# A change to a kernel

A Trainium2 kernel in raw Bass. Each change is traced through the code before it is run; then its result is given, and at the end why.

## The inputs

The reference program's inputs, by name, type and shape:

~~~text
L0_attn_x: float32 [4, 2048, 256]
L0_attn_Wq_down: float32 [256, 1024]
L0_attn_Wk_down: float32 [256, 1024]
L0_attn_Wv_down: float32 [256, 1024]
L0_attn_Wq_up_c: float32 [64, 8]
L0_attn_Wq_up_e: float32 [64, 8]
L0_attn_Wk_up_c: float32 [64, 8]
L0_attn_Wk_up_e: float32 [64, 8]
L0_attn_Wv_up: float32 [64, 16]
L0_attn_Wc: float32 [256, 256]
L0_ffn_W_fc: float32 [1024, 256]
L0_ffn_ln_w: float32 [1024]
L0_ffn_ln_b: float32 [1024]
L0_ffn_W_proj: float32 [256, 1024]
~~~

## The kernel

This version passes the check below. Parts that the changes do not touch are left out, as marked.

~~~python
import concourse.bass as bass
from concourse import mybir
from contextlib import ExitStack
fp32 = mybir.dt.float32
fp16 = mybir.dt.float16
bf16 = mybir.dt.bfloat16
ALU = mybir.AluOpType
ACT = mybir.ActivationFunctionType
AX = mybir.AxisListType
P = 128
B, T, C = 4, 2048, 256
H, L, DH = 16, 64, 16
HID = 1024
CC = C // P
HC = HID // P
CH = 512
NCH = B * T // CH
SUB = CH // P
TC = T // CH
G = 4
NQ = B * H // G
QB = H // G
PARTS = 3
LN_EPS = 1e-5
W_EPS = 1e-6
def grant(eng, *credits):
    for sem, value in credits:
        eng.nop().then_inc(sem, value)
class Steps:
    def __init__(self, eng, sem, per):
        self.eng, self.sem, self.per, self.n, self.base = eng, sem, per, 0, 0
    def start(self, turn):
        self.base, self.n = turn * self.per, 0
    def done(self, instruction):
        self.n += 1
        instruction.then_inc(self.sem, 1)
    def wait(self):
        self.eng.wait_ge(self.sem, self.base + self.n)
    def end(self):
        assert self.n == self.per, (self.n, self.per)
def wait_apart(eng, spare, sem, count, past, value):
    if not isinstance(count, int):
        count = eng.snap(count)
    eng.reg_mov(spare, count)
    eng.wait_ge(past, value)
    eng.wait_ge(sem, count)
def make_weights(nc, io, w):
    with ExitStack() as ctx:
        def sb(name, shape, dt=fp32):
            return ctx.enter_context(nc.sbuf_tensor(name, shape, dt))
        def sem(name):
            return ctx.enter_context(nc.semaphore(name))
# ... lines 53 to 73 left out
        tp = [ctx.enter_context(nc.psum_tensor(f"wp_t{i}", [P, CH], fp32)) for i in range(2)]
        fo = [ctx.enter_context(nc.psum_tensor(f"wp_f{i}", [P, CH], fp32)) for i in range(2)]
        th = [ctx.enter_context(nc.psum_tensor(f"wp_h{i}", [P, 1024], fp16)) for i in range(2)]
        sm = ctx.enter_context(nc.psum_tensor("wp_s", [P, CH], fp32))
# ... lines 78 to 120 left out
        def _(pool):
            pool.memset(w["ident"][:, :], 0.0).then_inc(s_pool, 1)
            pool.memset(idh[:, :], 0.0).then_inc(s_pool, 1)
            pool.wait_ge(s_pool, 2)
            for m in (w["ident"], idh):
                pool.affine_select(out=m[:, :], in_=m[:, :], compare_op=ALU.not_equal, fill=1.0, base=0,
                                   pattern=[[-1, P]], channel_multiplier=1).then_inc(s_const, 1)
            pool.memset(ones[:, :], 1.0).then_inc(s_const, 1)
            pool.memset(w["mhalf"][:, :], -0.5).then_inc(s_const, 1)
            pool.memset(w["mean_col"][:, :], 1.0 / HID).then_inc(s_const, 1)
            pool.wait_ge(s_wmax, 1)
            pool.partition_all_reduce(w["wall"][:, :], wmax[:, :], P, bass.bass_isa.ReduceOp.max).then_inc(s_wall, 1)
# ... lines 133 to 239 left out
            def transpose_fc():
                pe.wait_ge(s_ter, 2)
                for cc in range(CC):
                    for hc in range(HC):
                        i = pe.transpose(th[cc][:, hc * P:(hc + 1) * P], fter[:, hc, cc * P:(cc + 1) * P], idh[:, :])
                    i.then_inc(s_th, 1)
            def transpose_proj():
                pv = pter[:, :, :].rearrange("p a (q k) -> p a k q", k=HC)
                for n in range(2):
                    pe.wait_ge(s_thr, n + 1)
                    for k in range(4):
                        for oc in range(2):
                            i = pe.transpose(th[n][:, k * C + oc * P:k * C + (oc + 1) * P], pv[:, oc, 4 * n + k, :], idh[:, :])
                    i.then_inc(s_th, 1)
# ... lines 254 to 264 left out
def project_and_feed_forward(nc, io, w, scr):
    with ExitStack() as ctx:
        def sb(name, shape, dt=fp32):
            return ctx.enter_context(nc.sbuf_tensor(name, shape, dt))
        def sem(name):
            return ctx.enter_context(nc.semaphore(name))
# ... lines 271 to 297 left out
        R = sb("R", [P, SUB, C])
        bank = [ctx.enter_context(nc.psum_tensor(f"bank{i}", [P, CH], fp32)) for i in range(8)]
# ... lines 300 to 334 left out
        STORES = 2 * 3 * PARTS
# ... lines 336 to 344 left out
                def store_part(m, tile):
                    sp.wait_ge(part_ready, ch * 4 + 2 * m + tile + 1)
                    rows = [(0, P, 0, 8)] if tile == 0 else [(0, 64, 8, 4), (64, 64, 12, 4)]
                    for a in range(PARTS):
                        for p0, n, e0, ne in rows:
                            dst = qk_v[m][a, bass.ds(b, 1), :, e0:e0 + ne, bass.ds(t * CH, CH)]
                            sp.dma_start(dst, part[2 * m + tile][p0:p0 + n, a, :]).then_inc(part_stored, 16)
# ... lines 352 to 375 left out
            def rsqrt(out, in_):
                return pool.tensor_tensor(out=out[:, :], in0=in_[:, :], in1=w["mhalf"][:, :], op=ALU.pow)
            def add_constant(par, loaded):
                pool.wait_ge(x_loaded[par], loaded)
                pool.tensor_tensor(out=xc[par][:, :, :], in0=X[par][:, :, :],
                                   in1=w["CB"][:, None, :].to_broadcast([P, SUB, C]), op=ALU.add).then_inc(xc_ready, 1)
# ... lines 382 to 403 left out
                    rsqrt(frs, fve).then_inc(frs_ready, 1)
                    me.end()
        @block.vector
        def _(dve):
            me = Steps(dve, steps, 19)
            spare = dve.alloc_register("spare_of_dve")
            def stats(x, loaded, count):
                dve.wait_ge(loaded, count)
                for s in range(SUB):
                    i = dve.bn_stats(st6[:, s, :], x[:, s, :])
                me.done(i)
                wait_apart(dve, spare, steps, me.base + me.n, x_loaded[0], 16)
                for s in range(SUB):
                    i = dve.bn_aggr(mv[:, s, :], st6[:, s, :])
                me.done(i)
                me.wait()
                dve.tensor_scalar(ve[:, :], mv[:, :, 1], LN_EPS, None, ALU.add).then_inc(stats_ready, 1)
            def normalise(x, count):
                dve.wait_ge(rstd_ready, count)
                me.done(dve.scalar_tensor_tensor(out=nmr[:, :], in0=mv[:, :, 0], scalar=-1.0, in1=rstd[:, :],
                                                 op0=ALU.mult, op1=ALU.mult))
                me.wait()
                for s in range(SUB):
                    i = dve.tensor_scalar(xn[:, s, :], x[:, s, :], rstd[:, s:s + 1], nmr[:, s:s + 1],
                                          ALU.mult, ALU.add)
                i.then_inc(xn_ready, 1)
            def low_x(turn):
                dve.wait_ge(xT_ready, turn * (2 * CC) + 2 * CC)
                dve.tensor_tensor(out=xl[:, :, :], in0=xT[:, :, :], in1=xh[:, :, :], op=ALU.subtract)\
                    .then_inc(xl_ready, 1)
            def low_g(ch, hc):
                dve.wait_ge(gh_ready, ch * HC + hc + 1)
                dve.scalar_tensor_tensor(out=gl[:, hc, :], in0=g[:, hc, 0, :], scalar=w["lnw"][:, hc:hc + 1],
                                         in1=gh[:, hc, :], op0=ALU.mult, op1=ALU.subtract).then_inc(gl_ready, 1)
            def split_rest(dst, rest):
                me.done(dve.tensor_copy(dst[:, 1, :], rest[:, :]))
                me.wait()
                return dve.tensor_tensor(out=dst[:, 2, :], in0=rest[:, :], in1=dst[:, 1, :], op=ALU.subtract)
            def read_plain(m, ch):
                dve.wait_ge(part_stored, ch * (16 * STORES) + 16)
                dve.wait_ge(high_ready, ch * 2 + m + 1)
                dve.tensor_tensor(out=plain_rest[:, :], in0=bank[2 * m][:, :], in1=part[2 * m][:, 0, :], op=ALU.subtract)\
                    .then_inc(qk_read, 1)
            def split_plain(m, ch):
                dve.wait_ge(qk_read, ch * 4 + 2 * m + 1)
                split_rest(part[2 * m], plain_rest).then_inc(part_ready, 1)
            def read_rotated(m, ch, t):
                src = bank[2 * m + 1]
                dve.wait_ge(qk_ready, ch * 4 + 2 * m + 2)
                dve.tensor_tensor(out=rope[:, :], in0=src[:, :], in1=w["cos"][:, t], op=ALU.mult)
                for p0 in (0, 64):
                    i = dve.tensor_tensor(out=rot[64 - p0:128 - p0, :], in0=src[p0:p0 + 64, :],
                                          in1=w["sin"][p0:p0 + 64, t], op=ALU.mult)
                i.then_inc(qk_read, 1)
            def split_rotated(m, ch):
                dst = part[2 * m + 1]
                dve.wait_ge(qk_read, ch * 4 + 2 * m + 2)
                me.done(dve.tensor_tensor(out=rope[:, :], in0=rope[:, :], in1=rot[:, :], op=ALU.add))
                me.wait()
                me.done(dve.tensor_copy(dst[:, 0, :], rope[:, :]))
                me.wait()
                me.done(dve.tensor_tensor(out=rest[:, :], in0=rope[:, :], in1=dst[:, 0, :], op=ALU.subtract))
                me.wait()
                split_rest(dst, rest).then_inc(part_ready, 1)
            dve.memset(xn[:, 0, 0:1], 0.0).then_inc(ffn_read, 4)
            stats(X[0], x_loaded[0], 16)
            normalise(X[0], 1)
            low_x(0)
            first = me.n
            with dve.Fori(0, NCH // 2) as i2:
                for par in range(2):
                    ch = i2 * 2 + par
                    me.start(ch)
                    me.base = me.base + first
                    t = bass.ds((ch % TC) * CH, CH)
                    for hc in range(2):
                        low_g(ch, hc)
                    stats(X[1 - par], x_loaded[1 - par], i2 * 16 + 16 + 16 * par)
                    for hc in range(2, 5):
                        low_g(ch, hc)
                    dve.wait_ge(xT_in_psum, ch * 2 + 2)
                    normalise(X[1 - par], ch + 2)
                    low_g(ch, 5)
                    read_plain(0, ch)
                    split_plain(0, ch)
                    low_g(ch, 6)
                    low_g(ch, 7)
                    read_rotated(0, ch, t)
                    split_rotated(0, ch)
                    read_plain(1, ch)
                    read_rotated(1, ch, t)
                    low_x(ch + 1)
                    split_plain(1, ch)
                    split_rotated(1, ch)
                    for s in range(SUB):
                        dve.wait_ge(ffn_ready, ch * 4 + s + 1)
                        me.done(dve.tensor_copy(fst[:, s, :], bank[s][:, C:C + 2]))
                        me.wait()
                        dve.scalar_tensor_tensor(out=ft[:, s, :], in0=w["NB"][:, :], scalar=fst[:, s, 0:1],
                                                 in1=bank[s][:, 0:C], op0=ALU.mult, op1=ALU.add).then_inc(ffn_read, 1)
                    me.done(dve.tensor_tensor(out=fmm[:, :], in0=fst[:, :, 0], in1=fst[:, :, 0], op=ALU.mult))
                    me.wait()
                    dve.scalar_tensor_tensor(out=fve[:, :], in0=fst[:, :, 1], scalar=LN_EPS, in1=fmm[:, :],
                                             op0=ALU.add, op1=ALU.subtract).then_inc(fvar_ready, 1)
                    dve.wait_ge(frs_ready, ch + 1)
                    me.done(dve.tensor_scalar(frw[:, :], frs[:, :], w["wmax"][:, 0:1], None, ALU.mult))
                    me.wait()
                    dve.wait_ge(ffn_read, ch * 4 + 8)
                    dve.wait_ge(xc_ready, ch + 1)
                    dve.wait_ge(R_stored, ch * 16 + 16)
                    for s in range(SUB):
                        i = dve.scalar_tensor_tensor(out=R[:, s, :], in0=ft[:, s, :], scalar=frw[:, s:s + 1],
                                                     in1=xc[par][:, s, :], op0=ALU.mult, op1=ALU.add)
                    i.then_inc(R_ready, 1)
                    me.end()
        @block.scalar
        def _(act):
            def xT_evac(turn):
                for cc in range(CC):
                    act.wait_ge(xT_in_psum, turn * 2 + cc + 1)
                    act.activation(xh[:, cc, :], bank[4 + cc][:, :], ACT.Copy).then_inc(xT_ready, 1)
                    act.activation(xT[:, cc, :], bank[4 + cc][:, :], ACT.Copy).then_inc(xT_ready, 1)
            def high(m, ch):
                act.wait_ge(part_stored, ch * (16 * STORES) + 16)
                act.wait_ge(qk_ready, ch * 4 + 2 * m + 1)
                act.activation(part[2 * m][:, 0, :], bank[2 * m][:, :], ACT.Copy).then_inc(high_ready, 1)
            xT_evac(0)
            with act.Fori(0, NCH) as ch:
                for hc in range(HC + 1):
                    if hc < HC:
                        act.wait_ge(h_ready, ch * HC + hc + 1)
                        act.activation(g[:, hc, 0, :], hidden_bank[hc % 4][:, :], ACT.Gelu).then_inc(h_read, 1)
                    if hc:
                        act.wait_ge(h_read, ch * HC + hc + 4)
                        act.activation(gh[:, hc - 1, :], g[:, hc - 1, 0, :], ACT.Copy, scale=w["lnw"][:, hc - 1:hc])\
                            .then_inc(gh_ready, 1)
                        act.activation(g[:, hc - 1, 1, :], g[:, hc - 1, 0, :], ACT.Square).then_inc(g2_ready, 1)
                    if hc == 6:
                        high(0, ch)
                high(1, ch)
                act.wait_ge(v_stored, ch * (16 * QB) + 16)
                for k in range(2):
                    act.wait_ge(v_ready, ch * 2 + k + 1)
                    act.activation(Vs[:, 2 * k:2 * k + 2, :], bank[4 + k][:, :].rearrange("p (s c) -> p s c", s=2),
                                   ACT.Copy).then_inc(v_read, 1)
                xT_evac(ch + 1)
        @block.tensor
        def _(pe):
            def transposes(turn):
                pe.wait_ge(xn_ready, turn + 1)
                for cc in range(CC):
                    for s in range(SUB):
                        i = pe.transpose(bank[4 + cc][:, s * P:(s + 1) * P], xn[:, s, cc * P:(cc + 1) * P], w["ident"][:, :])
                    i.then_inc(xT_in_psum, 1)
            def down_projection(ch, s):
                pe.wait_ge(qk_read, ch * 4 + s + 1)
                for hc in range(HC):
                    for k, x in enumerate((gh, gl)):
                        pe.matmul(bank[s][:, 0:C], lhsT=x[:, hc, s * P:(s + 1) * P], rhs=w["WP"][:, hc, :],
                                  start=hc + k == 0, stop=hc + k == HC)
            def hidden_means(s):
                for k in range(2):
                    i = pe.matmul(bank[s][:, C + k:C + k + 1], lhsT=gsum[:, k, s * P:(s + 1) * P], rhs=w["mean_col"][:, :],
                                  start=True, stop=True)
                i.then_inc(ffn_ready, 1)
            pe.matmul(bank[6][:, 0:1], lhsT=w["ident"][:, :], rhs=w["ident"][:, 0:1], start=True, stop=True)\
                .then_inc(h_read, 4)
            transposes(0)
            with pe.Fori(0, NCH) as ch:
                pe.wait_ge(xl_ready, ch + 1)
                for hc in range(HC):
                    pe.wait_ge(h_read, ch * HC + hc + 1)
                    for k, (cc, x) in enumerate(((0, xh), (1, xh), (0, xl), (1, xl))):
                        i = pe.matmul(hidden_bank[hc % 4][:, :], lhsT=w["WF"][:, cc, hc * P:(hc + 1) * P], rhs=x[:, cc, :],
                                      start=k == 0, stop=k == 3)
                    i.then_inc(h_ready, 1)
                for t in range(4):
                    pe.wait_ge(ffn_read, ch * 4 + t + 1)
                    for cc in range(CC):
                        i = pe.matmul(bank[t][:, :], lhsT=w["WQK"][:, cc, t * P:(t + 1) * P], rhs=xT[:, cc, :],
                                      start=cc == 0, stop=cc == CC - 1)
                    i.then_inc(qk_ready, 1)
                pe.wait_ge(h_read, (ch + 1) * HC + 4)
                for k in range(2):
                    for a in range(2):
                        s = 2 * k + a
                        for cc in range(CC):
                            i = pe.matmul(bank[4 + k][:, a * C:(a + 1) * C], lhsT=xT[:, cc, s * P:(s + 1) * P],
                                          rhs=w["WV"][:, cc, :], start=cc == 0, stop=cc == CC - 1)
                    i.then_inc(v_ready, 1)
                pe.wait_ge(gl_ready, ch * HC + HC)
                down_projection(ch, 0)
                down_projection(ch, 1)
                pe.wait_ge(v_read, ch * 2 + 2)
                transposes(ch + 1)
                down_projection(ch, 2)
                down_projection(ch, 3)
                pe.wait_ge(gsum_ready, ch + 1)
                for s in range(SUB):
                    hidden_means(s)
ST, SM, PT = 2, 3, 6
SLOTS = 3
UNITS = sum(2 * G * (c + 1) for c in range(TC))
PAIRS = UNITS // 2
DIAG = 2 * SUB * TC
BLOCKS = [(h, t, k) for h in range(G) for t in range(T // P) for k in range(t // SUB + 1)]
NB = len(BLOCKS)
QROWS = (0, 0, 0, 1, 1, 2)
KROWS = (0, 1, 2, 0, 1, 0)
KD = len(QROWS) * DH
LAG = 2
ORDER = [(c, j, CH - P * max(0, j - SUB * c)) for c in range(TC) for j in range(SUB * (c + 1))]
def block_width(g):
    h, t, k = BLOCKS[g]
    return P * (t % SUB + 1) if k == t // SUB else CH
def plan_blocks():
    steps = []
    for n in range(PAIRS + LAG):
        if n < PAIRS:
            steps += [2 * ORDER[n][2]] * 2
        if n >= LAG:
            steps += [4 * ORDER[n - LAG][2]]
    total = sum(steps)
    work = [block_width(g) + 64 for g in range(NB)]
    plan, done, seen, g = [], 0, 0, 0
    for columns in steps:
        seen += columns
        share = min(1.0, seen / (SPREAD * total)) * sum(work)
        now = []
        while g < NB and done + work[g] / 2 <= share:
            now.append(g)
            done += work[g]
            g += 1
        plan.append(now)
    assert g == NB
    return plan
SPREAD = 0.94
TRANSPOSE = PAIRS - 2
PLAN = plan_blocks()
LOADS = 2 * len(QROWS)
def load_qk(sp, scr, quad, q, k, loaded):
    b, hq = quad // QB, quad % QB
    for name, dst, rows in (("Q", q, QROWS), ("K", k, KROWS)):
        for r, a in enumerate(rows):
            src = scr[name].rearrange("a b (q h e) t -> a b q e h t", h=G, e=DH)[a]
            if isinstance(quad, int):
                src = src[b, hq]
            else:
                src = src[bass.ds(b, 1), bass.ds(hq, 1), :, :, :].rearrange("b q e h t -> (b q e) h t")
            sp.dma_start(dst[r * DH:(r + 1) * DH, :, :], src).then_inc(loaded, 16)
def attention(nc, w, scr):
    with ExitStack() as ctx:
        def sb(name, shape, dt=fp32):
            return ctx.enter_context(nc.sbuf_tensor(name, shape, dt))
        def sem(name):
            return ctx.enter_context(nc.semaphore(name))
        Q = [w["Q0"]] + [sb(f"Q{i}", [KD + 2, G, T], bf16) for i in range(1, SLOTS)]
        K = [w["K0"]] + [sb(f"K{i}", [KD + 2, G, T], bf16) for i in range(1, SLOTS)]
        Vr = sb("V_raw", [P, T // P, G * DH])
        V = [sb(f"V{i}", [P, T // P, G, 2 * DH]) for i in range(SLOTS)]
        prob = [sb(f"prob{i}", [P, 2, CH]) for i in range(PT)]
        Y = sb("Y", [P, T])
        pm = sb("pm", [P, G, T // P, TC])
        ones = sb("ones_b", [P, 2 * G * T // P], bf16)
        m = sb("m", [P, P])
        mh = sb("mh", [G * T // P, P], bf16)
        ml = sb("ml", [G * T // P, P], bf16)
        mask = sb("mask", [P, CH], bf16)
        st = [ctx.enter_context(nc.psum_tensor(f"st{i}", [P, 2, CH], fp32)) for i in range(ST)]
        sm = [ctx.enter_context(nc.psum_tensor(f"sm{i}", [P, CH], fp32)) for i in range(SM)]
        pv = ctx.enter_context(nc.psum_tensor("pv", [P, CH], fp32))
        consts = sem("consts")
        pool_steps = sem("pool_steps")
        qk_loaded = [w["qk_loaded0"]] + [sem(f"qk_loaded{i}") for i in range(1, SLOTS)]
        ones_made = sem("ones_made")
        ones_placed = sem("ones_placed")
        v_loaded = sem("v_loaded")
        v_placed = sem("v_placed")
        st_ready = sem("st_ready")
        exp_done = sem("exp_done")
        masked = sem("masked")
        pair_used = sem("pair_used")
        pv_read = sem("pv_read")
        y_stored = sem("y_stored")
        sm_ready = sem("sm_ready")
        sm_read = sem("sm_read")
        m_ready = sem("m_ready")
        mrow_hi = sem("mrow_hi")
        m_loaded = sem("m_loaded")
        block = ctx.enter_context(nc.Block())
        YS = 2 * G
        order = ORDER
        diag = [j >= SUB * c for c, j, _ in order]
        def quads(eng, body):
            with eng.Fori(0, NQ // SLOTS) as it:
                for k in range(SLOTS):
                    body(it * SLOTS + k, k, False)
            body(NQ - 1, (NQ - 1) % SLOTS, True)
        @block.sync
        def _(sp):
            def load_v(quad):
                src = scr["V"].rearrange("n (j p) d -> n p j d", p=P)
                src = src[quad] if isinstance(quad, int) else \
                    src[bass.ds(quad, 1), :, :, :].rearrange("n p j d -> (n p) j d")
                sp.dma_start(Vr[:, :, :], src).then_inc(v_loaded, 16)
            def load_m(slot, count):
                sp.wait_ge(sm_read, count * (NB + 1) + SM)
                for r, src in enumerate((mh, ml)):
                    sp.dma_start(Q[slot][KD + r:KD + r + 1, :, :],
                                 src[:, :]).then_inc(m_loaded, 16)
            def body(quad, slot, last):
                if not last:
                    sp.wait_ge(pair_used, quad * PAIRS + PT // 2)
                    nxt = (slot + 2) % SLOTS
                    load_qk(sp, scr, (quad + 2) % NQ, Q[nxt], K[nxt], qk_loaded[nxt])
                    sp.wait_ge(v_placed, quad + 1)
                    load_v(quad + 1)
                    load_m((slot + 1) % SLOTS, quad + 2)
                sp.wait_ge(pv_read, quad * TC + TC + 1)
                for h in range(G):
                    row = quad * (G * DH) + h * DH
                    sp.dma_start(scr["Y"][bass.ds(row, DH), :], Y[2 * DH * h:2 * DH * h + DH, :]).then_inc(y_stored, 16)
                    sp.dma_start(scr["L"][bass.ds(quad * G + h, 1), :],
                                 Y[2 * DH * h + DH:2 * DH * h + DH + 1, :]).then_inc(y_stored, 16)
            grant(sp, (pv_read, 1), (y_stored, 16))
            load_v(0)
            sp.wait_ge(ones_made, 1)
            for s in range(SLOTS):
                sp.dma_start(K[s][KD:KD + 2, :, :], ones[:, :]).then_inc(ones_placed, 16)
            load_qk(sp, scr, 1, Q[1], K[1], qk_loaded[1])
            load_m(0, 1)
            quads(sp, body)
            sp.wait_ge(y_stored, 16 + 16 * YS * NQ)
            for s in range(SLOTS):
                sp.wait_ge(qk_loaded[s], 16 * LOADS * len([n for n in range(NQ + 1) if n % SLOTS == s]))
        @block.gpsimd
        def _(pool):
            spare = pool.alloc_register("spare_of_pool")
            pool.memset(ones[:, :], 1.0).then_inc(ones_made, 1)
            pool.memset(mask[:, :], 0.0).then_inc(pool_steps, 1)
            pool.wait_ge(pool_steps, 1)
            pool.affine_select(out=mask[:, CH - P:], in_=mask[:, CH - P:], compare_op=ALU.is_ge, fill=-1e30, base=0,
                               pattern=[[-1, P]], channel_multiplier=1).then_inc(consts, 1)
            def place_v(quad, slot):
                wait_apart(pool, spare, v_loaded, quad * 16 + 16, pool_steps, 1)
                pool.tensor_copy(V[slot][:, :, :, 0:DH], Vr[:, :, :].rearrange("p j (h d) -> p j h d", h=G))\
                    .then_inc(v_placed, 1)
            def body(quad, slot, last):
                d = 0
                for n, (c, j, width) in enumerate(order):
                    if n == 4 and not last:
                        place_v(quad + 1, (slot + 1) % SLOTS)
                    if not diag[n]:
                        continue
                    for u in (2 * n, 2 * n + 1):
                        x = prob[(slot * UNITS + u) % PT][:, :, 0:P]
                        wait_apart(pool, spare, exp_done, quad * UNITS + (u + 1 + ST), pool_steps, 1)
                        pool.affine_select(out=x, in_=x, compare_op=ALU.is_ge, fill=0.0, base=0,
                                           pattern=[[0, 2], [1, P]], channel_multiplier=-1).then_inc(masked, 1)
                        d += 1
                assert d == DIAG
            for s in range(SLOTS):
                pool.memset(V[s][:, :, :, DH:2 * DH], 1.0)
            place_v(0, 0)
            quads(pool, body)
        @block.scalar
        def _(act):
            def body(quad, slot, last):
                def evac(c):
                    ends = sum(x[0] <= c for x in order)
                    act.wait_ge(pair_used, quad * PAIRS + ends + PT // 2)
                    if c == 0:
                        act.wait_ge(y_stored, quad * (16 * YS) + 16)
                    act.activation(Y[:, c * CH:(c + 1) * CH], pv[:, :], ACT.Copy).then_inc(pv_read, 1)
                for n, (c, j, width) in enumerate(order):
                    act.wait_ge(pair_used, quad * PAIRS + n + 1)
                    for u in (2 * n, 2 * n + 1):
                        act.wait_ge(st_ready, quad * UNITS + u + 1)
                        act.activation(prob[(slot * UNITS + u) % PT][:, :, 0:width], st[u % ST][:, :, 0:width], ACT.Exp)\
                            .then_inc(exp_done, 1)
                    if n >= LAG and order[n - LAG][0] != order[n - LAG + 1][0]:
                        evac(order[n - LAG][0])
                evac(TC - 1)
            quads(act, body)
        @block.vector
        def _(dve):
            spare = dve.alloc_register("spare_of_dve_a")
            def block_max(g, base, ring):
                h, t, k = BLOCKS[g]
                width = P * (t % SUB + 1) if k == t // SUB else CH
                x = sm[(ring + g) % SM][:, 0:width]
                if k == t // SUB:
                    wait_apart(dve, spare, sm_ready, base + g + 1, consts, 1)
                    dve.tensor_tensor_reduce(x, x, mask[:, CH - width:], 1.0, -3e38, ALU.add, ALU.max,
                                             pm[:, h, t, k:k + 1]).then_inc(sm_read, 1)
                else:
                    dve.wait_ge(sm_ready, base + g + 1)
                    dve.tensor_reduce(out=pm[:, h, t, k:k + 1], in_=x, axis=AX.X, op=ALU.max).then_inc(sm_read, 1)
            def row_max(quad, base, ring):
                dve.wait_ge(sm_read, base + NB + SM)
                dve.tensor_reduce(out=m[:, 0:G * T // P], in_=pm[:, :, :, :].rearrange("p h t k -> p (h t) k"), axis=AX.X, op=ALU.max)\
                    .then_inc(m_ready, 1)
                x = sm[(ring + NB) % SM][0:G * T // P, 0:P]
                dve.wait_ge(sm_ready, base + NB + 1)
                if not isinstance(quad, int):
                    dve.wait_ge(m_loaded, quad * 32)
                dve.tensor_scalar(mh[:, :], x, -1.0, None, ALU.mult).then_inc(mrow_hi, 1)
                dve.wait_ge(mrow_hi, quad + 1)
                dve.scalar_tensor_tensor(out=ml[:, :], in0=x, scalar=-1.0, in1=mh[:, :], op0=ALU.mult, op1=ALU.subtract)\
                    .then_inc(sm_read, 1)
            def maxima(quad, slot):
                base, ring = quad * (NB + 1), slot * (NB + 1)
                for g in range(NB):
                    block_max(g, base, ring)
                row_max(quad, base, ring)
            dve.memset(m[:, :], 0.0)
            dve.memset(pm[:, :, :, :], -3e38).then_inc(sm_read, SM)
            maxima(0, 0)
            def body(quad, slot, last):
                if not last:
                    maxima(quad + 1, (slot + 1) % SLOTS)
            quads(dve, body)
        @block.tensor
        def _(pe):
            def scores_for_max(g, quad, slot):
                h, t, k = BLOCKS[g]
                width = block_width(g)
                dst = sm[(slot * (NB + 1) + g) % SM]
                pe.wait_ge(sm_read, quad * (NB + 1) + g + 1)
                pe.matmul(dst[:, 0:width], lhsT=Q[slot][0:KD, h, t * P:(t + 1) * P],
                          rhs=K[slot][0:KD, h, k * CH:k * CH + width], start=True, stop=True).then_inc(sm_ready, 1)
            def transpose_m(quad, slot):
                pe.wait_ge(sm_read, quad * (NB + 1) + NB + 1)
                pe.wait_ge(m_ready, quad + 1)
                pe.transpose(sm[(slot * (NB + 1) + NB) % SM][:, 0:P], m[:, :], w["ident"][:, :])\
                    .then_inc(sm_ready, 1)
            def scores(quad, slot, u):
                c, j, width = order[u // 2]
                pe.wait_ge(exp_done, quad * UNITS + u + 1)
                for a in range(2):
                    h = 2 * (u % 2) + a
                    i = pe.matmul(st[u % ST][:, a, 0:width], lhsT=K[slot][:, h, j * P:(j + 1) * P],
                                  rhs=Q[slot][:, h, (c + 1) * CH - width:(c + 1) * CH], start=True, stop=True)
                i.then_inc(st_ready, 1)
            def weighted_sums(quad, slot, n):
# ... lines 849 to 853 left out
                else:
                    pe.wait_ge(exp_done, quad * UNITS + 2 * n + 2 + ST)
                for h in range(G):
                    i = pe.matmul(pv[2 * DH * h:2 * DH * (h + 1), CH - width:CH], lhsT=V[slot][:, j, h, :],
                                  rhs=prob[(slot * UNITS + 2 * n + h // 2) % PT][:, h % 2, 0:width],
                                  start=j == 0, stop=j == SUB * (c + 1) - 1, tile_position=(0, 2 * DH * h))
                    if h == G - 1:
                        i.then_inc(pair_used, 1)
            pe.matmul(pv[:, 0:1], lhsT=w["ident"][:, :], rhs=w["ident"][:, 0:1], start=True, stop=True).then_inc(exp_done, ST)
            pe.matmul(pv[:, 0:1], lhsT=w["ident"][:, :], rhs=w["ident"][:, 0:1], start=True, stop=True).then_inc(pair_used, PT // 2)
            pe.wait_ge(qk_loaded[0], 16 * LOADS)
            for g in range(NB):
# ... lines 866 to 868 left out
            def body(quad, slot, last):
# ... lines 870 to 876 left out
                def next_blocks():
                    for g in () if last else next(plan):
                        scores_for_max(g, quad + 1, nxt)
                for n in range(PAIRS + LAG):
                    for u in (2 * n, 2 * n + 1) if n < PAIRS else ():
                        scores(quad, slot, u)
                        next_blocks()
                    if not last and n == TRANSPOSE:
                        transpose_m(quad + 1, nxt)
                    if n >= LAG:
                        weighted_sums(quad, slot, n - LAG)
                        next_blocks()
            quads(pe, body)
BUFS = 4
def project_out(nc, io, w, scr):
    with ExitStack() as ctx:
        def sb(name, shape, dt=fp32):
            return ctx.enter_context(nc.sbuf_tensor(name, shape, dt))
        def sem(name):
            return ctx.enter_context(nc.semaphore(name))
        Wc = sb("Wc", [P, CC, C])
        ones = sb("ones16", [H, CC, H // CC, DH])
        E = sb("E", [H, CC, H // CC, DH])
        Y = [sb(f"Yt{i}", [P, CC, CH]) for i in range(BUFS)]
# ... lines 901 to 903 left out
        R = [sb(f"Rt{i}", [P, SUB, C]) for i in range(BUFS)]
        out = [sb(f"out{i}", [P, SUB, C]) for i in range(BUFS)]
        pr = [ctx.enter_context(nc.psum_tensor(f"pr{i}", [P, CH], fp32)) for i in range(4)]
        po = [ctx.enter_context(nc.psum_tensor(f"po{i}", [P, 2, C], fp32)) for i in range(4)]
# ... lines 908 to 921 left out
        def chunks(eng, body):
            with eng.Fori(0, NCH // BUFS) as turn:
                for k in range(BUFS):
                    body(turn, turn * BUFS + k, k)
        @block.sync
        def _(sp):
            grant(sp, (added, 2 * BUFS), *((s, 16) for s in out_stored))
            def body(b, ch, t):
                sp.wait_ge(added, ch * 2 + 2)
                sp.dma_start(sums[t][:, None, :], L_v[bass.ds(b, 1), t, :, :].rearrange("b h q -> h b q"))\
                    .then_inc(in_loaded[t], 16)
                sp.dma_start(Y[t][:, None, :, :], Y_v[bass.ds(b, 1), t, :, :, :].rearrange("b p a q -> p b a q"))\
                    .then_inc(in_loaded[t], 16)
                sp.dma_start(R[t][:, None, :, :], R_v[bass.ds(ch, 1), :, :, :].rearrange("n p s c -> p n s c"))\
                    .then_inc(in_loaded[t], 16)
            chunks(sp, body)
        @block.gpsimd
        def _(pool):
            pool.memset(ones[:, :, :, :], 1.0).then_inc(e_ready, 1)
            pool.wait_ge(e_ready, 1)
            pool.affine_select(out=E[:, :, :, :], in_=ones[:, :, :, :], compare_op=ALU.is_equal, fill=0.0, base=0,
                               pattern=[[-(H // CC), CC], [-1, H // CC], [0, DH]], channel_multiplier=1).then_inc(e_ready, 1)
        @block.vector
        def _(dve):
            def invert(turn, k):
                dve.wait_ge(in_loaded[k], turn * 48 + 48)
                dve.reciprocal(rl[k][:, :], sums[k][:, :]).then_inc(inverted, 1)
            def body(turn, ch, k, last=False):
                for a in range(CC):
                    dve.wait_ge(spread, ch * 2 + a + 1)
                    dve.tensor_tensor(out=Yn[k][:, a, :], in0=Y[k][:, a, :], in1=pr[2 * (k % 2) + a][:, :], op=ALU.mult)\
                        .then_inc(normed, 1)
                if not last:
                    invert(turn if k < BUFS - 1 else turn + 1, (k + 1) % BUFS)
                dve.wait_ge(out_stored[k], turn * 16 + 16)
                for j in range(2):
                    dve.wait_ge(projected, ch * 2 + j + 1)
                    dve.tensor_tensor(out=out[k][:, 2 * j:2 * j + 2, :], in0=R[k][:, 2 * j:2 * j + 2, :],
                                      in1=po[2 * (k % 2) + j][:, :, :], op=ALU.add).then_inc(added, 1)
# ... lines 961 to 967 left out
        def _(act):
            def body(turn, ch, k):
                act.wait_ge(added, ch * 2 + 2 * BUFS + 2)
                act.dma_start(O_v[bass.ds(ch, 1), :, :, :].rearrange("n p s c -> p n s c"), out[k][:, None, :, :])\
                    .then_inc(out_stored[k], 16)
            act.dma_start(Wc[:, :, :], io["Wc"].rearrange("(a p) c -> p a c", p=P)).then_inc(wc_loaded, 16)
            chunks(act, body)
            for k in range(BUFS):
                act.wait_ge(out_stored[k], 16 + 16 * (NCH // BUFS))
        @block.tensor
        def _(pe):
            def spread_out(turn, ch, k):
                pe.wait_ge(inverted, ch + 1)
                for a in range(CC):
                    pe.matmul(pr[2 * (k % 2) + a][:, :], lhsT=E[:, a, :, :].rearrange("k h d -> k (h d)"), rhs=rl[k][:, :],
                              start=True, stop=True).then_inc(spread, 1)
            def body(turn, ch, k, last=False):
                pe.wait_ge(normed, ch * 2 + 2)
                for j in range(2):
                    for s in range(2):
                        for a in range(CC):
                            i = pe.matmul(po[2 * (k % 2) + j][:, s, :], lhsT=Yn[k][:, a, (2 * j + s) * P:(2 * j + s + 1) * P],
                                          rhs=Wc[:, a, :], start=a == 0, stop=a == CC - 1)
                    i.then_inc(projected, 1)
                if not last:
                    spread_out(turn, ch + 1, (k + 1) % BUFS)
# ... lines 994 to 1001 left out
def build(nc, io):
    scr = {
        "Q": nc.dram_tensor("scratch_q", (PARTS, B, H * DH, T), bf16).ap(),
        "K": nc.dram_tensor("scratch_k", (PARTS, B, H * DH, T), bf16).ap(),
        "V": nc.dram_tensor("scratch_v", (NQ, T, G * DH), fp32).ap(),
        "R": nc.dram_tensor("scratch_r", (B * T, C), fp32).ap(),
        "Y": nc.dram_tensor("scratch_y", (B * H * DH, T), fp32).ap(),
        "L": nc.dram_tensor("scratch_l", (B * H, T), fp32).ap(),
    }
    with ExitStack() as ctx:
        w = {"ident": ctx.enter_context(nc.sbuf_tensor("ident", [P, P], fp32)),
             "Q0": ctx.enter_context(nc.sbuf_tensor("Q0", [KD + 2, G, T], bf16)),
             "K0": ctx.enter_context(nc.sbuf_tensor("K0", [KD + 2, G, T], bf16)),
             "qk_loaded0": ctx.enter_context(nc.semaphore("qk_loaded0"))}
        with ExitStack() as early:
            for name, shape, dt in (("mhalf", [P, SUB], fp32), ("mean_col", [P, 1], fp32), ("WQK", [P, CC, 4 * P], fp32),
# ... lines 1018 to 1020 left out
                w[name] = early.enter_context(nc.sbuf_tensor("w" + name, shape, dt))
            w["X"] = [early.enter_context(nc.sbuf_tensor(f"x{i}", [P, SUB, C], fp32)) for i in range(2)]
            w["x_loaded"] = [early.enter_context(nc.semaphore(f"x_loaded{i}")) for i in range(2)]
# ... lines 1024 to 1027 left out
_INS = {"x": "L0_attn_x", "Wq_down": "L0_attn_Wq_down", "Wk_down": "L0_attn_Wk_down", "Wv_down": "L0_attn_Wv_down",
# ... lines 1029 to 1031 left out
def _rope_tables():
    import numpy as np
    half = DH // 2
    inv = (1.0 / np.float32(10000.0) ** (np.arange(0, half, 2, dtype=np.float32) / np.float32(half))).astype(np.float32)
    emb = np.concatenate([np.arange(T, dtype=np.float32)[:, None] * inv] * 2, axis=-1)
    dim = np.array([2 * (r % 4) + r // 64 for r in range(P)])
    cos, sin = [f(emb)[:, dim].T.astype(np.float32) for f in (np.cos, np.sin)]
    return np.ascontiguousarray(cos), np.concatenate([sin[64:], -sin[:64]])
def kernel(**inputs):
# ... lines 1041 to 1051 left out
    for name, a in arrays.items():
        io[name[3:]] = nc.dram_tensor(name, a.shape, _mybir.dt.from_np(a.dtype), kind="ExternalInput").ap()
    io["out"] = nc.dram_tensor("out_0", arrays["in_x"].shape, _mybir.dt.float32, kind="ExternalOutput").ap()
# ... lines 1055 to 1058 left out
~~~

## The check

Each version is built for the chip and then run in the instruction-level simulator with its race detector on. The run must end, and the outputs must be finite and agree with the reference within bounds. A version can fail by a data race, a semaphore race, a deadlock, NaN or inf, wrong values, a read of memory that it has not written, or a refusal by the build. The simulator fills memory that was never written with NaN and refuses most reads of bytes that still belong to an earlier tile.

## Change 1, to the kernel above

~~~diff
--- before.py
+++ after.py
@@ -601,7 +601,7 @@
                 pe.wait_ge(gsum_ready, ch + 1)
                 for s in range(SUB):
                     hidden_means(s)
-ST, SM, PT = 2, 3, 6
+ST, SM, PT = 2, 3, 8
 SLOTS = 3
 UNITS = sum(2 * G * (c + 1) for c in range(TC))
 PAIRS = UNITS // 2
@@ -611,7 +611,7 @@
 QROWS = (0, 0, 0, 1, 1, 2)
 KROWS = (0, 1, 2, 0, 1, 0)
 KD = len(QROWS) * DH
-LAG = 2
+LAG = 3
 ORDER = [(c, j, CH - P * max(0, j - SUB * c)) for c in range(TC) for j in range(SUB * (c + 1))]
 def block_width(g):
     h, t, k = BLOCKS[g]
@@ -638,7 +638,7 @@
     assert g == NB
     return plan
 SPREAD = 0.94
-TRANSPOSE = PAIRS - 2
+TRANSPOSE = PAIRS - 3
 PLAN = plan_blocks()
 LOADS = 2 * len(QROWS)
 def load_qk(sp, scr, quad, q, k, loaded):
~~~

### Trace

1. The diff in order.
 - `PT` 6→8: `prob` grows to eight tiles. The ring index `% PT`, the `pair_used` grant `PT // 2`, and the offsets in the SP and ACT waits all follow.
 - `LAG` 2→3: alters PE's `PAIRS + LAG` loop, the place of `weighted_sums` and `evac`, and the step list in `plan_blocks`.
 - `TRANSPOSE` 38→37: moves `transpose_m` in PE's queue. It touches `sm`, `sm_read`, `m_ready` and `sm_ready`.

2. Space. Bytes per partition:
 - Q and K 6×16384 = 98304; Vr 4096; V 24576; prob 8×4096 = 32768; Y 8192
 - pm 1024; ones 256; m 512; mh and ml 512; mask 1024; ident 512

 The sum is 171776, against about 208 KiB usable (the Trainium skill, SBUF page). PSUM is unchanged: st 4 banks, sm 3, pv 1. It fits.

3. Does the prob ring stay continuous? `UNITS` = 8·(1+2+3+4) = 80 and `PAIRS` = 40. 80 % 8 = 0, and the wrap from slot 2 to slot 0 (240) is also 0 mod 8. ACT waits `pair_used >= quad * PAIRS + n + 1` with 4 granted, so pair n needs pair n-4 consumed. Pair 4 writes tiles 0 and 1 after pair 0 is used; pair 39 waits for pair 35. Four pairs of tiles match the grant of four, so the ring closes.

4. Do PE and ACT block each other with a lag of three? At n=6 PE issues scores 12 and 13, then `weighted_sums` of pair 3. Score 12 waits `exp_done` 13, which is ST=2 plus units 0..10. Exp of pair 5 needs pair 1 used, which PE issued at n=4. ACT at n=6 runs exp of pair 6 (needs pair 2, issued at n=5), then `evac(0)` with `pair_used >= 4 + 4`, met by pair 3. Later evacuations fall at n=14 and n=26, and `evac(TC - 1)` follows the loop with PE's trips 40..42 supplying pairs 37..39. No cycle here. The pv guard is in the left-out part of `weighted_sums`.

5. SP waits `quad * PAIRS + PT // 2`. With a grant of 4 this still means every pair of the earlier quads is consumed before their Q/K slot is reloaded. Closed by `.then_inc(pair_used, PT // 2)` using the same constant.

6. Are all blocks of the next quad issued before `transpose_m`? That call waits `sm_read >= quad * (NB + 1) + NB + 1` and `m_ready >= quad + 1`. `m_ready` comes from `row_max`, which DVE reaches only after all `NB` calls of `block_max`. PE must therefore have issued blocks 0..159 earlier in its own queue. `NB` = 4 heads × 40 = 160.

7. Plan totals. Sum of widths in `ORDER`: 24×512 + 4×1280 = 17408, so `total` = 8×17408 = 139264. Work: 4×(17408 + 40×64) = 79872. The share saturates when seen reaches 0.94×139264 = 130908.

8. Baseline for calibration: LAG 2, transpose at n=38 after that trip's scores. Still unseen are the scores of pair 39 (4×128 = 512) and the sums of pairs 36..39 (4×1280 = 5120). Seen = 133632, above 130908, so every block is already out. This agrees with the passing code.

9. After the change, at n=37 after its scores, the unseen part is:
 - scores of pairs 38 and 39: 4×(256+128) = 1536
 - sums of pairs 34..39: 4×(512+512+512+384+256+128) = 9216

 Seen = 139264 − 10752 = 128512, below 130908. The share is 128512/130908.16 = 0.98170 of 79872, about 1462 short of the full work.

10. Which blocks are out? The last four (h=3, t=15, k=0..3) each have work 576, and the test is `done + work[g] / 2 <= share`. Block 159 needs a shortfall of at most 288, block 158 at most 864, block 157 at most 1440, block 156 at most 2016. With 1462, block 156 is issued and blocks 157, 158 and 159 are not. They are left for `next_blocks()` calls after the transpose. The assertion `g == NB` still holds, because the final share is full, so `plan_blocks` does not object.

11. Follow quad 0. PE reaches `transpose_m(1, nxt)` and waits `sm_read >= 161 + 161 = 322`. The increments are 3 initially, 161 from quad 0's maxima, and 157 from quad 1's issued blocks: 321 at most. The wait falls one short. DVE sits in `block_max(157, ...)` on `sm_ready`, which only PE's later matmul can raise. `m_ready >= 2` is unreachable as well. PE's MATMULs keep program order (the Trainium skill, TensorE page) and this wait stands ahead of blocks 157..159 in its stream, so nothing overtakes it. Lines 870 to 876 of the PE body are left out, but the printed calls take blocks from the plan by `next(plan)` in the order counted.

12. Weighing. The ring growth, the evacuation shift and the space total all close. The transpose moved one trip earlier while the longer lag left more columns unseen, so three blocks stand behind a wait that needs them. That cycle is certain on every schedule, in the first quad. The forecast is a deadlock between PE and DVE.

Verdict before the run: it deadlocks (chance of passing: 3 in 100).

### Result

The version deadlocked.

~~~text
DeadlockException: Deadlock detected!
simulate(): machine quiescent with 7 timeline(s) still parked — deadlock:
  Core 0: PE waits for DVE, DVE waits for PE.
  The program has branches, so an instruction said to be still to come may never run.
  Core 0: PE is stuck at I-8893 (RegisterAlu, just before kernel.py:838): sm_read (Sem169) is 321 and must be >= 322. DVE I-12761 (ISA, kernel.py:797) adds 1 on each pass of its loop, and DVE is stuck in that loop at I-5720; 482 more instructions would add to it.
  Core 0: DVE is stuck at I-5720 (TensorReduce, kernel.py:801): sm_ready (Sem168) is 318 and must be >= 319. PE I-7681 (Matmult, kernel.py:833) adds 1 on each pass of its loop, and PE is stuck in that loop at I-8893; 482 more instructions would add to it.
  Core 0: ACT is stuck at I-3339 (RegisterAlu, just before kernel.py:782): pair_used (Sem165) is 38 and must be >= 39. PE I-7756 (Matmult, kernel.py:857) adds 1 on each pass of its loop, and PE is stuck in that loop at I-8893; 159 more instructions would add to it.
  Core 0: PL is stuck at I-2336 (TensorScalarAffineSelect, kernel.py:761): exp_done (Sem163) is 78 and must be >= 79. ACT I-2912 (Activation, kernel.py:782) adds 1 on each pass of its loop, and ACT is stuck in that loop at I-3339; 319 more instructions would add to it.
  Core 0: SP is stuck at I-1821 (DMACopy, kernel.py:712): sm_read (Sem169) is 321 and must be >= 325. DVE I-12761 (ISA, kernel.py:797) adds 1 on each pass of its loop, and DVE is stuck in that loop at I-5720; 482 more instructions would add to it.
~~~

## Trying a fix

Step 11 predicts this stop: PE waits for `sm_read` 322 at 321, while DVE waits for `sm_ready` 319 at 318. Steps 9 and 10 give the arithmetic. A repair must pace all 160 blocks ahead of trip 37's `transpose_m`; lowering `SPREAD` does so and keeps the earlier transpose.

~~~diff
--- before.py
+++ after.py
@@ -638,5 +638,5 @@
     assert g == NB
     return plan
-SPREAD = 0.94
+SPREAD = 0.92
 TRANSPOSE = PAIRS - 3
 PLAN = plan_blocks()
~~~

The share now saturates at 0.92 × 139264 = 128122.88 columns, below the 128512 seen after trip 37's scores. All blocks therefore precede `transpose_m`, and `g == NB` still holds. No tile or semaphore count changes. DVE's `block_max` needs only PE's results and the finished mask, so denser blocks close no cycle. The unprinted guards of `weighted_sums` under the longer lag are the remaining risk, since the deadlock stopped quad 0 early; success is likely. Chance of passing: 90 in 100.

The patched version passed the check.

The run confirms that the lower `SPREAD` cures the deadlock with all three changed lines kept; the patched version was not run on a chip. It gives up some spreading of the next quad's blocks. "A repair must pace all 160 blocks ahead of trip 37" is too strict: they need only precede `transpose_m`, and moving that call later also qualifies. `plan_blocks` could assert this order; `g == NB` does not.

## Why change 1 failed

The rule comes from the code: a wait must not stand ahead, in one engine's stream, of instructions that lead to increments without which its count cannot be reached. Before the change, the later transpose and the shorter lag let the plan's share fill up first.

A chip would be harmed too: these are real semaphore waits, and the Trainium skill (debugging hangs page) names an unsatisfiable set of waits as a cause of hangs. A chip was not run.

The trace in hindsight. The forecast of a deadlock was right, and steps 9 to 11 decided it. The column count is computed, not printed, but the message's counts fit the number of blocks issued. Step 11 leaned on the left-out start of PE's body for how `plan` is set; the counts in the message settle that doubt. Step 4 left the `pv` guard open in the left-out part of `weighted_sums`. The patched version keeps `PT` at 8, `LAG` at 3 and `TRANSPOSE` at `PAIRS - 3`, so its pass supports steps 3 to 5 under the simulator.

To carry over. When a lag or a hand-placed call moves in a schedule whose work is shared out by a running total, recompute which items are issued before the call, and compare that with the count its wait demands.
